# A change to a kernel

A Trainium2 kernel in raw Bass. Each change is traced through the code before it is run; then its result is given, and at the end why.

## The inputs

From the reference program:

~~~python
kernel_name = 'mk_adaln_attn_ffn_d2_seqx_r8_2a09cc'
~~~

The reference program's inputs, by name, type and shape:

~~~text
x: float32 [32, 32, 256]
itok_B_1_198: int32 [32]
itok_B_0_7: int32 [32]
cond_1: float32 [32, 1]
itok_Bx257_0_4111: int32 [32, 257]
itok_B_37_3939: int32 [32]
L0_cond_weights: float32 [200, 32, 32]
L0_attn_ln_g: float32 [256]
L0_attn_ln_b: float32 [256]
L0_attn_Wq: float32 [256, 256]
L0_attn_bq: float32 [256]
L0_attn_Wk: float32 [256, 256]
L0_attn_bk: float32 [256]
L0_attn_Wv: float32 [256, 256]
L0_attn_bv: float32 [256]
L0_attn_Wo: float32 [256, 256]
L0_attn_bo: float32 [256]
L0_cond2_Wg: float32 [256, 1024]
L0_cond2_Wu: float32 [256, 1024]
L0_cond2_Wd: float32 [1024, 256]
L0_cond2_Ag: float32 [8, 256, 16]
L0_cond2_Bg: float32 [8, 16, 1024]
L0_cond2_Au: float32 [8, 256, 16]
L0_cond2_Bu: float32 [8, 16, 1024]
L0_cond2_Ad: float32 [8, 1024, 16]
L0_cond2_Bd: float32 [8, 16, 256]
L0_ffn_w_gate: float32 [1024, 256]
L0_ffn_w_up: float32 [1024, 256]
L0_ffn_w_down: float32 [256, 1024]
L1_cond_Wq: float32 [256, 256]
L1_cond_Wk: float32 [256, 256]
L1_cond_Wv: float32 [256, 256]
L1_cond_Wo: float32 [256, 256]
L1_attn_Wq: float32 [256, 256]
L1_attn_Wk: float32 [256, 256]
L1_attn_Wv: float32 [256, 256]
L1_attn_Wo: float32 [256, 256]
L1_attn_bank_weights: float32 [16, 4]
L1_attn_memories: float32 [4, 16, 16, 16]
L1_attn_memory_norms: float32 [4, 16, 16]
L1_cond2_Wq: float32 [256, 256]
L1_cond2_Wk: float32 [128, 256]
L1_cond2_Wv: float32 [128, 256]
L1_cond2_Wo: float32 [256, 256]
L1_cond2_q_norm_scale: float32 [32]
L1_cond2_k_norm_scale: float32 [32]
L1_cond2_k_blocks: float32 [4112, 4, 16, 32]
L1_cond2_v_blocks: float32 [4112, 4, 16, 32]
L1_ffn_Wr: float32 [16, 256]
L1_ffn_bias: float32 [16]
L1_ffn_Wg: float32 [16, 256, 128]
L1_ffn_Wu: float32 [16, 256, 128]
L1_ffn_Wd: float32 [16, 128, 256]
L1_ffn_sWg: float32 [256, 128]
L1_ffn_sWu: float32 [256, 128]
L1_ffn_sWd: float32 [128, 256]
~~~

## The kernel

This version passes the check below. Parts that the changes do not touch are left out, as marked.

~~~python
import itertools
from contextlib import ExitStack
import numpy as np
import concourse.bass as bass
from concourse import mybir
F32 = mybir.dt.float32
F32R = mybir.dt.float32r
I32 = mybir.dt.int32
U32 = mybir.dt.uint32
ALU = mybir.AluOpType
ACT = mybir.ActivationFunctionType
AXX = mybir.AxisListType.X
# ... lines 13 to 16 left out
NT = T // P
# ... lines 18 to 82 left out
def layout(i):
# ... lines 84 to 87 left out
    f["mix_table"] = i["L0_cond_weights"].reshape(-1, 32)
# ... lines 89 to 161 left out
def program(nc, small_at, x_tok_d, x_feat_d, mix_table, small_d, ints_d, wA_d, wB_d, wF_d, wG_d, wL_d, wP_d,
# ... lines 163 to 167 left out
    with ExitStack() as ctx:
        sems = {}
        def sem(name):
            if name not in sems:
                sems[name] = ctx.enter_context(nc.semaphore(name))
            return sems[name]
# ... lines 174 to 208 left out
        mix_w = cut(work, 12288, 256).rearrange("p (g f) -> p g f", g=NT)
# ... lines 210 to 220 left out
        mix_rows = int_buf(NT)
# ... lines 222 to 262 left out
        class Attention:
# ... lines 264 to 273 left out
            def wait(self, engine, name, count):
                engine.wait_ge(self.s(name), count + (0 if self.biased else ATT_TOTAL[name]))
# ... lines 276 to 561 left out
        class Gated:
# ... lines 563 to 589 left out
            def count(self, name, n):
                for layer in self.earlier:
                    n += (4 if name in ("out", "x_hi", "x_lo") else
                          layer.n_splits if name in ("gu_hi", "gu_lo", "dn_hi", "dn_lo") else
                          0 if name in ("z_done", "z_ready", "z_hi", "z_lo", "zd_ready", "sum_done") else layer.n_units)
                return n
            def wait(self, engine, name, n):
                engine.wait_ge(self.s(name), self.count(name, n))
# ... lines 598 to 1525 left out
        def after(n, t=work, top=[r0 + 704]):
# ... lines 1527 to 1530 left out
        before = after(P)
# ... lines 1532 to 1537 left out
        rows_of = [rows_both[:, c] for c in range(2)]
# ... lines 1539 to 1723 left out
                done(tt(place[:, g], place[:, g], over, ALU.add))
                yield
            else:
                done(tt(second_delta, ahead[1], known, ALU.subtract))
                settled()
                done(tt(later, later, over_experts(second_delta), ALU.mult))
                settled()
                done(tt(place[:, g], place[:, g], later, ALU.add))
            settled()
            done(tt(own, place[:, g].unsqueeze(1).to_broadcast([P, 2, 4, NE]), pick[:, :, g], ALU.mult))
            yield
            settled()
            done(reduce(placef[:, :, g], own, AXX, ALU.add))
            yield
            settled()
            nc.vector.tensor_copy(placei[:, :, g], placef[:, :, g]).then_inc(sem("route_place"), 1)
            state["route_step"] = step[0]
        def route_vector(dve):
            for c in range(2):
                nc.vector.tensor_copy(rows_of[c][:, :, D + 1].bitcast(I32), token_id[:, c * NT:(c + 1) * NT])\
                    .then_inc(sem("route_step1"), 1)
            for c in range(2):
                nc.vector.tensor_tensor(rows_of[c][:, 0:4, D], rst[:, 0:4, c], rst[:, 0:4, 4], ALU.mult)\
                    .then_inc(sem("route_step1"), 1)
            for _ in state["first_half"]:
                pass
            for _ in route_half(dve, 1):
                pass
        def over_vector(dve):
            tt, ts = nc.vector.tensor_tensor, nc.vector.tensor_scalar
            step = [state["route_step"]]
            def link(ins):
                ins.then_inc(sem("route_step1"), 1)
                step[0] += 1
                dve.wait_ge(sem("route_step1"), step[0])
            by_tile = lambda a: a.unsqueeze(1).to_broadcast([P, NOVER, NE])
            number = ebase[:, 0:NOVER].unsqueeze(2).to_broadcast([P, NOVER, NE])
            link(tt(tiles[1], tiles[1], tiles[0], ALU.subtract))
            link(nc.vector.scalar_tensor_tensor(ahead[1], ahead[1], upto[0][:, NE - 1:NE], ahead[0], ALU.add, ALU.subtract))
            link(nc.vector.scalar_tensor_tensor(upto[1], tiles[1], float(P), ahead[1], ALU.mult, ALU.add))
            yield
            link(tt(over_oh, by_tile(ahead[0]), number, ALU.is_le))
            yield
            for edge, sign in ((upto[0], ALU.subtract), (ahead[1], ALU.add), (upto[1], ALU.subtract)):
                link(tt(over_b, by_tile(edge), number, ALU.is_le))
                link(tt(over_oh, over_oh, over_b, sign))
                yield
            link(tt(over_t, over_oh, by_tile(const("e16")), ALU.mult))
            yield
            link(nc.vector.tensor_reduce(jw, over_t, AXX, ALU.add))
            link(ts(jw, jw, float(P), const("slot_at"), ALU.mult, ALU.add))
            nc.vector.tensor_copy(over_w, jw).then_inc(sem("route_place"), 1)
        PIECES = (slice(0, 1), slice(1, 6), slice(6, NE), slice(NE, N_TILE))
        def tile_x(t):
            return x_tile[:, t, :]
        def tile_w(t):
            return w_low[:, t, :] if t < LOW else w_high[:, t - LOW, :] if t < NE else w_over[t - NE]
        def experts_tensor(pe):
            def turn(t):
                pe.wait_ge(sem(f"x_read{sum(t >= piece.start for piece in PIECES) - 1}"), 16)
                if t >= 2:
                    pe.wait_ge(sem("tile_x"), t - 1)
                for k in range(KC):
                    tr = nc.tensor.transpose(ps[:, 6 + t % 2, k * P:(k + 1) * P], tile_x(t)[:, k * P:(k + 1) * P], ident)
                tr.then_inc(sem("tile_turned"), 1)
            def gate_up(t):
                pe.wait_ge(sem("tile_x"), t + 1)
                if t >= NE:
                    pe.wait_ge(sem(f"w_over{(t - NE) % 3}"), 16 * ((t - NE) // 3 + 1))
                if t >= 2:
                    pe.wait_ge(sem("tile_h"), t - 1)
                for m in range(2):
                    for k in range(KC):
                        mm = nc.tensor.matmul(ps[:, t % 2, m * P:(m + 1) * P], tile_w(t)[:, (2 * m + k) * P:(2 * m + k + 1) * P],
                                              x_turned[:, t % 2, k * P:(k + 1) * P], start=(k == 0), stop=(k == KC - 1))
                mm.then_inc(sem("tile_gu"), 1)
            def down(t):
                pe.wait_ge(sem("tile_h"), t + 1)
                if t >= 2:
                    pe.wait_ge(sem("tile_y"), t - 1)
# ... lines 1804 to 1814 stand in the diff
                    down(t - 2)
            for q in range(4):
                pe.wait_ge(sem("chosen_sum"), q + 1)
                for k in range(KC):
                    for g in (2 * q, 2 * q + 1):
                        tr = nc.tensor.transpose(ps[:, 2 * q + k, (g % 2) * P:(g % 2 + 1) * P], chosen[:, g, 0, k * P:(k + 1) * P],
                                                 ident)
                tr.then_inc(sem("chosen_turned"), 1)
        def experts_vector(dve):
            def keep_x(t):
                dve.wait_ge(sem("tile_turned"), t + 1)
                if t >= 2:
                    dve.wait_ge(sem("tile_gu"), t - 1)
                nc.vector.tensor_copy(x_turned[:, t % 2, :], ps[:, 6 + t % 2, 0:D]).then_inc(sem("tile_x"), 1)
            def hidden(t):
                dve.wait_ge(sem("tile_act"), t + 1)
                if t >= 2:
                    dve.wait_ge(sem("tile_down"), t - 1)
                nc.vector.tensor_tensor(unit_h[:, t % 2, :], ps[:, t % 2, P:2 * P], unit[:, t % 2, :], ALU.mult)\
                    .then_inc(sem("tile_h"), 1)
            for t in range(N_TILE + 1):
                if t < N_TILE:
                    keep_x(t)
                if t >= 1:
                    hidden(t - 1)
            for q in range(5):
                if q < 4:
                    g = slice(2 * q, 2 * q + 2)
                    dve.wait_ge(sem(f"chosen{q}"), 16)
                    nc.vector.tensor_tensor(chosen[:, g, 0], chosen[:, g, 0], chosen[:, g, 1], ALU.add).then_inc(sem("chosen_sum"), 1)
                if q >= 1:
                    h = q - 1
                    dve.wait_ge(sem("chosen_turned"), h + 1)
                    to = xT[:, :, h * D:(h + 1) * D]
                    nc.vector.tensor_tensor(to, ps[:, 2 * h:2 * h + 2, 0:D], to, ALU.add).then_inc(sem("ffn_out"), 1)
        def experts_scalar(act):
            for t in range(N_TILE + 1):
                if t < N_TILE:
                    act.wait_ge(sem("tile_gu"), t + 1)
                    if t >= 2:
                        act.wait_ge(sem("tile_h"), t - 1)
                    nc.scalar.activation(unit[:, t % 2, :], ps[:, t % 2, 0:P], ACT.Silu).then_inc(sem("tile_act"), 1)
                if t >= 1:
# ... lines 1858 to 1864 stand in the diff
                        .then_inc(sem("tile_y"), 1)
        def send_half(pool, h):
            if h == 0:
# ... lines 1868 to 1880 stand in the diff
            for t in range(N_TILE):
                pool.wait_ge(sem("tile_y"), t + 1)
                send(chosen_d, by(tile_x(t)[:, D + 1:ROW]), y_tile[:, t % 8, :], None, bounds_check=2 * T - 1, oob_is_err=False)\
                    .then_inc(sem(f"y_sent{t // 4 % 2}"), 16)
        def route_exponents(act, h):
            g = slice(4 * h, 4 * h + 4)
            act.wait_ge(sem(f"route_step{h}"), ROUTE_SHIFTED[h])
            nc.scalar.activation(prb[:, g], prb[:, g], ACT.Exp).then_inc(sem("route_exp"), 1)
            nc.scalar.activation(rst[:, g, 0:2], rst[:, g, 0:2], ACT.Exp).then_inc(sem("route_exp"), 1)
        def keep_rows(act, b):
            act.wait_ge(sem("rows_made"), b + 1)
            for c in range(2):
                nc.scalar.activation(rows_of[c][:, 2 * b:2 * b + 2, 0:D],
                                     ps[:, ROW_BANK[b], :].rearrange("p (g f) -> p g f", g=2), ACT.Copy)\
                    .then_inc(sem("rows_kept"), 1)
        def route_scalar(act):
            keep_rows(act, 1)
            route_exponents(act, 1)
            keep_rows(act, 2)
            keep_rows(act, 3)
        att_a = Attention(xnT, 0, ("mix_out", 0), ("ld_wA", 16), True, xT)
        att_b = Attention(xT, 2048, ("ffn_out", 4), ("ld_late", 48), False, None)
        att_b.first_wait = fold_query
        att_b.beside_tensor = lambda pe, c: lin_query(pe, 0, c)
        att_b.beside_vector = lin_first_vector
        att_b.beside_scalar = lin_first_scalar
        def weights(base, *shapes):
            got = []
            for k, n in shapes:
                got.append(cut(wbig, base, k * n).rearrange("p (k n) -> p k n", k=k))
                base += k * n
            return got
        ag, au, wguA, wdA, bd = weights(0, (KC, P), (KC, P), (2 * KC + 2, HID), (HID // P, D + P), (1, D))
        wguB, wdB = weights(wF_d.shape[1], (2 * KC, HID), (HID // P, D))
        shared = w_high[:, NE - LOW, :]
        wguE, wdE = [shared[:, a:a + n * w].rearrange("p (k n) -> p k n", k=n) for a, n, w in ((0, 2 * KC, P), (2 * D, 1, D))]
        lora = {"first": [ag, au], "down_second": bd[:, 0, :]}
        state = {}
        def prep_vector(first):
            def run(dve, i):
                if "prep" not in state:
                    state["prep"] = prep_run(dve)
                state["prep"](PREP[first + i])
            return run
        def prep_tensor(pe, i):
            if i != SPREAD_UNIT:
                return
            pe.wait_ge(sem("prep_step"), N_SPREAD)
            nc.tensor.transpose(ps[:, 3, 0:B], krow[:, 0:P], ident[0:B, 0:B])
            nc.tensor.matmul(ps[:, 3, B:NGT], last32.rearrange("p q j -> p (q j)"), row("seqdiv"), start=True, stop=True)
            nc.tensor.matmul(ps[:, 3, 64:64 + 3 * B * NWR], row("ones"), spread.rearrange("p k b s -> p (k b s)"),
                             start=True, stop=True).then_inc(sem("prep_spread"), 1)
        def angles_scalar(act, i):
            if i != 15:
                return
            act.wait_ge(sem("prep_step"), N_PREP)
            nc.scalar.activation(sinb.rearrange("p g f -> p (g f)"), ang[:, :], ACT.Sin).then_inc(sem("rope_ready"), 1)
            nc.scalar.activation(cosb.rearrange("p g f -> p (g f)"), angc[:, :], ACT.Sin).then_inc(sem("rope_ready"), 1)
            lin_coef_scalar(act)
        def gather(dst, table, rows, bound=None):
            return nc.gpsimd.indirect_dma_start(
                dst, None, table, bass.IndirectOffsetOnAxis(ap=rows.bitcast(U32), axis=0),
                **({} if bound is None else {"bounds_check": bound, "oob_is_err": False}))
        def cached_rows(pool, i):
            if i == 0:
                pool.wait_ge(sem("ffn_z_done"), 4)
                pool.wait_ge(sem("prep_step"), N_SPREAD + 3)
            for t in range(i * B // UNITS, (i + 1) * B // UNITS):
                gather(kv[:, t, :], cache, key_rowi[:, t:t + 1]).then_inc(sem("cached"), 16)
        ffn_a = Gated([], xT, wguA, wdA, HID // P, ("att_out", 0), "ld_wF", ("att_pv_done", NT), ("att_pv_done", NT),
                      lora=lora, out_to=yT, extra_tensor=prep_tensor, extra_vector=prep_vector(0))
        ffn_b = Gated([ffn_a], yT, wguB, wdB, HID // P, ("ffn_out", 0), "ld_wG", ("ffn_up_done", 15), ("ffn_down_done", 15),
                      add=True, out_to=xT, extra_vector=prep_vector(UNITS), extra_scalar=angles_scalar, extra_gpsimd=cached_rows)
        ffn_a.following, ffn_b.early = ffn_b, 1
        moe = Gated([ffn_a, ffn_b], None, None, wdE, 1, None, "ld_wE", None, None)
        SHARED_BANK, SUM_BANK = ((7, LOGIT_BANK), (3, 2)), ((0, 1), (4, 5))
        def shared_tensor(pe):
            gu = shared_gu.rearrange("p (k m j) -> p k m j", k=KC, m=2)
            def gate_up(n):
                for m in range(2):
                    if SHARED_BANK[n][m] == LOGIT_BANK:
                        pe.wait_ge(sem("route_step1"), ROUTE_BIASED[1])
                    if SHARED_BANK[n][m] == 2:
                        pe.wait_ge(sem("route_place"), 2)
                    for k in range(KC):
                        mm = nc.tensor.matmul(ps[:, SHARED_BANK[n][m], :], gu[:, k, m, :], oT[:, k, n * HALF:(n + 1) * HALF],
                                              start=(k == 0), stop=(k == KC - 1))
                    mm.then_inc(sem("ffn_gate_done" if m == 0 else "ffn_up_done"), 1)
            def down(n):
                moe.wait(pe, "h_ready", n + 1)
                for oc in range(KC):
# ... lines 1972 to 1981 stand in the diff
            next(over)
            next(over)
            for n in range(2):
                moe.wait(dve, "up_done", n + 1)
                moe.wait(dve, "act_ready", n + 1)
                nc.vector.tensor_tensor(hid[:, n, :], ps[:, SHARED_BANK[n][1], :], gated[:, n, :], ALU.mult)\
                    .then_inc(sem("ffn_h_ready"), 1)
                next(over)
                next(over)
            for n in range(2):
                moe.wait(dve, "down_done", n + 1)
                for oc in range(KC):
                    to = xT[:, oc, n * HALF:(n + 1) * HALF]
                    nc.vector.tensor_tensor(to, ps[:, SUM_BANK[n][oc], :], to, ALU.add).then_inc(sem("ffn_out"), 1)
            for _ in over:
                pass
        def shared_scalar(act):
            for n in range(2):
                moe.wait(act, "gate_done", n + 1)
                nc.scalar.activation(gated[:, n, :], ps[:, SHARED_BANK[n][0], :], ACT.Silu).then_inc(sem("ffn_act_ready"), 1)
        block = ctx.enter_context(nc.Block())
        @block.sync
        def _(sp):
            sp.dma_start(ints[:, :], ints_d).then_inc(sem("ld_ints"), 16)
# ... lines 2006 to 2012 stand in the diff
            sp.dma_start(xT.rearrange("p c t -> p (c t)"), x_feat_d).then_inc(sem("ld_x_feat"), 16)
            n = wF_d.shape[1]
            pieces = 3
            cuts = [n * i // pieces for i in range(pieces + 1)]
            for i in range(pieces):
                sp.wait_ge(sem("att_scores_done"), i + 1)
                sp.dma_start(wbig[:, cuts[i]:cuts[i + 1]], wF_d[:, cuts[i]:cuts[i + 1]]).then_inc(sem("ld_wF"), 16)
            sp.wait_ge(sem("att_scores_done"), 4)
            sp.dma_start(wbig[:, n:n + wG_d.shape[1]], wG_d).then_inc(sem("ld_wG"), 16)
            sp.dma_start(wmid[:, 2048:4096], wB_d).then_inc(sem("ld_late"), 16)
            sp.dma_start(wmid[:, 4096:4096 + wL_d.shape[1]], wL_d).then_inc(sem("ld_late"), 16)
            sp.dma_start(wrt[:, :], wR_d).then_inc(sem("ld_late"), 16)
            sp.wait_ge(sem("att_out"), ATT_TOTAL["out"])
            sp.dma_start(sorted_d.rearrange("(t p) f -> p t f", p=P),
                         blank.unsqueeze(1).to_broadcast([P, N_TILE, ROW])).then_inc(sem("sorted_blank"), 16)
            sp.wait_ge(sem("ffn_out"), 8)
            sp.dma_start(wpage, wP_d).then_inc(sem("ld_wP"), 16)
            sp.dma_start(shared_gu, wE_d[NE * P:(NE + 1) * P, 0:2 * D]).then_inc(sem("ld_wP"), 16)
            for n in range(2):
                sp.wait_ge(sem("page_rot"), n + 1)
                sp.wait_ge(sem("page_v_raw"), n + 1)
                sp.dma_start(new_kv[n * HALF:(n + 1) * HALF, :].rearrange("(g p) f -> p g f", p=P),
                             newkv[:, 4 * n:4 * n + 4, :]).then_inc(sem("page_new"), 16)
            sp.wait_ge(sem("lin_scaled"), 16)
            sp.wait_ge(sem("lin_mem"), 4)
            sp.wait_ge(sem("overlay1"), 16 * 10)
# ... lines 2039 to 2045 stand in the diff
            sp.wait_ge(sem("route_place"), 3)
            sp.wait_ge(sem("ffn_out"), moe.count("out", 4))
            for j in range(NOVER):
                if j >= 3:
                    sp.wait_ge(sem(f"w_over{j % 3}"), 16 * (j // 3))
                row = nc.sync.value_load(over_w[0:1, j:j + 1], min_val=0, max_val=NE * P)
                sp.dma_start(w_over[j], wE_d[bass.ds(row, P), :]).then_inc(sem(f"w_over{j % 3}"), 16)
            sp.wait_ge(sem("y_sent0"), 16 * 16)
            sp.wait_ge(sem("y_sent1"), 16 * 15)
            for q in range(4):
                sp.dma_start(chosen[:, 2 * q:2 * q + 2].rearrange("p g c f -> p g (c f)"),
                             chosen_d.rearrange("(g p c) f -> p g (c f)", c=2, p=P)[:, 2 * q:2 * q + 2])\
                    .then_inc(sem(f"chosen{q}"), 16)
            for q in range(4):
                sp.wait_ge(sem("ffn_out"), moe.count("out", 4 + q + 1))
                sp.dma_start(out.rearrange("(c p) t -> p c t", p=P)[:, :, q * D:(q + 1) * D],
                             xT[:, :, q * D:(q + 1) * D]).then_inc(sem("stored"), 16)
            sp.wait_ge(sem("stored"), 64)
        @block.gpsimd
# ... lines 2065 to 2071 stand in the diff
            pool.wait_ge(sem("ffn_down_done"), ffn_b.count("down_done", 16))
            nc.gpsimd.memset(vpar.rearrange("p g a h d -> p (g a h d)"), 0.0).then_inc(sem("zeroed"), 1)
            nc.gpsimd.memset(pdiag.rearrange("p r h q -> p (r h q)"), 0.0).then_inc(sem("zeroed"), 1)
            pool.wait_ge(sem("cached"), 16 * B)
            att_b.gpsimd(pool)
            pool.wait_ge(sem("att_pv_done"), 2 * NT)
            nc.gpsimd.tensor_tensor(token_low, const("token").unsqueeze(1).to_broadcast([P, 3, P]),
                                    const("quad")[:, 0:3].unsqueeze(2).to_broadcast([P, 3, P]), ALU.mult)\
                .then_inc(sem("page_token"), 1)
            nc.gpsimd.tensor_tensor(token_high, const("token"), const("quad")[:, 3:4].to_broadcast([P, P]), ALU.mult)\
                .then_inc(sem("page_token"), 1)
            pool.wait_ge(sem("prep_step"), N_PREP)
            order = [t for q4 in range(B // 4) for t in [B + q4] + list(range(4 * q4, 4 * q4 + 4))]
            pool.wait_ge(sem("page_new"), 32)
            pool.wait_ge(sem("page_rot"), 2)
            for n, t in enumerate(order):
                q4 = n // 5
                if q4 >= 4 and n % 5 == 0:
                    pool.wait_ge(sem(f"overlay{q4 % 4}"), 16 * 5)
                gather(kv[:, t, :], new_kv, new_rowi[:, t:t + 1], T - 1).then_inc(sem(f"overlay{q4 % 4}"), 16)
            send_half(pool, 0)
            send_half(pool, 1)
            experts_gpsimd(pool)
        @block.scalar
        def _(act):
            act.wait_ge(sem("masks"), 1)
            z = zeros.unsqueeze(1).to_broadcast([P, 8, 512])
            nc.scalar.activation(vpar.rearrange("p g a h d -> p g (a h d)"), z, ACT.Copy).then_inc(sem("zeroed"), 1)
            nc.scalar.activation(pdiag.rearrange("p r h q -> p (r h q)").rearrange("p (k x) -> p k x", k=8), z, ACT.Copy)\
                .then_inc(sem("zeroed"), 1)
            for h in range(2):
                act.wait_ge(sem("mix_var"), h + 1)
                nc.scalar.activation(rstd[:, 4 * h:4 * h + 4], rstd[:, 4 * h:4 * h + 4], ACT.Sqrt)\
                    .then_inc(sem("mix_sqrt"), 1)
            att_a.scalar(act)
            ffn_a.scalar(act)
            ffn_b.scalar(act)
            act.wait_ge(sem("ffn_down_done"), ffn_b.count("down_done", 16))
            att_b.scalar(act)
            lin_scalar(act)
            page_scalar(act)
            route_scalar(act)
            shared_scalar(act)
            experts_scalar(act)
        @block.vector
        def _(dve):
            nc.vector.memset(zeros, 0.0).then_inc(sem("masks"), 1)
            dve.wait_ge(sem("ld_ints"), 16)
            nc.vector.scalar_tensor_tensor(mix_rows, ints[:, 0:NT], 32.0, ints[:, ints_d.shape[1] - NT:ints_d.shape[1]],
                                           ALU.mult, ALU.add).then_inc(sem("mix_rows"), 1)
            dve.wait_ge(sem("ld_early"), 16)
            nc.vector.tensor_scalar(admask[:, :], ints[:, 2 * NT:2 * NT + B], const("adapter"), None, ALU.is_equal)\
                .then_inc(sem("masks"), 1)
            nc.vector.memset(blank[:, 0:D + 1], 0.0).then_inc(sem("masks"), 1)
            nc.vector.tensor_copy(blank[:, D + 1:ROW].bitcast(I32), no_token).then_inc(sem("masks"), 1)
            nc.vector.tensor_scalar(temps[:, :], const("temp"), 4.0, 0.25, ALU.min, ALU.mult).then_inc(sem("masks"), 1)
            def mix_moments(pair):
                dve.wait_ge(sem("mixed"), 2 * pair + 2)
                for g in (2 * pair, 2 * pair + 1):
                    nc.vector.bn_stats(stats[:, g, :], ps[:, pair, (g % 2) * D:(g % 2 + 1) * D]).then_inc(sem("mix_moments"), 1)
                for g in (2 * pair, 2 * pair + 1):
                    dve.wait_ge(sem("mix_moments"), 4 * pair + g % 2 + 1)
                    nc.vector.bn_aggr(meanvar[:, g, :], stats[:, g, :]).then_inc(sem("mix_moments"), 1)
            def mix_normalize(h):
                q = slice(4 * h, 4 * h + 4)
                dve.wait_ge(sem("mix_moments"), 8 * h + 8)
                nc.vector.tensor_scalar(rstd[:, q], meanvar[:, q, 1], 1e-5, None, ALU.add).then_inc(sem("mix_var"), 1)
                dve.wait_ge(sem("mix_sqrt"), h + 1)
                nc.vector.reciprocal(rstd[:, q], rstd[:, q]).then_inc(sem("mix_rstd"), 1)
                dve.wait_ge(sem("mix_rstd"), h + 1)
                for g in range(4 * h, 4 * h + 4):
                    nc.vector.tensor_scalar(xn_tok[:, g, :], ps[:, g // 2, (g % 2) * D:(g % 2 + 1) * D],
                                            meanvar[:, g, 0:1], rstd[:, g:g + 1], ALU.subtract, ALU.mult)\
                        .then_inc(sem("mix_norm"), 1)
            def mix_affine(h):
                for c in range(KC):
                    dve.wait_ge(sem("mix_turned"), 2 * h + c + 1)
                    nc.vector.tensor_scalar(xnT[:, c, h * HALF:(h + 1) * HALF], ps[:, 4 + 2 * c + h, :],
                                            const("ln_g")[:, c:c + 1], const("ln_b")[:, c:c + 1], ALU.mult, ALU.add)\
                        .then_inc(sem("mix_out"), 1)
            mix_moments(0)
            mix_moments(1)
            mix_normalize(0)
            mix_moments(2)
            mix_affine(0)
            mix_moments(3)
            mix_normalize(1)
            mix_affine(1)
            att_a.vector(dve)
            dve.wait_ge(sem("masks"), 5)
            ffn_a.vector(dve)
            ffn_b.vector(dve)
            lin_coef(dve)
            keep_fold(dve)
            att_b.vector(dve)
            lin_vector(dve)
            page_vector(dve)
            route_vector(dve)
            shared_vector(dve)
            experts_vector(dve)
        @block.tensor
# ... lines 2173 to 2179 stand in the diff
                                          start=True, stop=True)
                mm.then_inc(sem("mixed"), 1)
            def mix_turn(h):
                for c in range(KC):
                    for g in range(4 * h, 4 * h + 4):
                        pe.wait_ge(sem("mix_norm"), g + 1)
                        tr = nc.tensor.transpose(ps[:, 4 + 2 * c + h, (g % 4) * P:(g % 4 + 1) * P],
                                                 xn_tok[:, g, c * P:(c + 1) * P], ident)
                    tr.then_inc(sem("mix_turned"), 1)
            for g in range(6):
                mix(g)
            pe.wait_ge(sem("ld_early"), 16)
            mix_turn(0)
            mix(6)
            mix(7)
            att_a.second_input = lambda: mix_turn(1)
            att_a.tensor(pe)
            ffn_a.tensor(pe)
            ffn_b.tensor(pe)
            att_b.tensor(pe)
            lin_tensor(pe)
            page_tensor(pe)
            route_tensor(pe)
            shared_tensor(pe)
            experts_tensor(pe)
def kernel(**inputs):
    import concourse.bacc as _bacc
    from concourse.bass_utils import run_bass_kernel_spmd as _run
    nc = _bacc.Bacc("TRN2", target_bir_lowering=False, num_devices=1)
    arrays, args = {}, []
    packed, small_at = layout({k: np.asarray(v) for k, v in inputs.items()})
    for name in ("x_tok", "x_feat", "mix_table", "small", "ints", "wA", "wB", "wF", "wG", "wL", "wP", "cache", "wR", "wE"):
        a = np.ascontiguousarray(packed[name])
        arrays[f"in_{name}_dram"] = a
        args.append(nc.dram_tensor(f"in_{name}_dram", a.shape, mybir.dt.from_np(a.dtype), kind="ExternalInput").ap())
    args.append(nc.dram_tensor("out_0_dram", (D, T), F32, kind="ExternalOutput").ap())
    program(nc, small_at, *args)
    r = _run(nc, [arrays], core_ids=[0])
    return r.results[0]["out_0_dram"].T.reshape(B, S, D)
~~~

## The check

Each version is built for the chip and then run in the instruction-level simulator with its race detector on. The run must end, and the outputs must be finite and agree with the reference within bounds. A version can fail by a data race, a semaphore race, a deadlock, NaN or inf, wrong values, a read of memory that it has not written, or a refusal by the build. The simulator fills memory that was never written with NaN and refuses most reads of bytes that still belong to an earlier tile.

## Change 1, to the kernel above

~~~diff
--- before.py
+++ after.py
@@ -1804,11 +1804,12 @@
                 nc.tensor.matmul(ps[:, 4 + t % 2, 0:D], unit_h[:, t % 2, :], tile_w(t)[:, 2 * D:3 * D], start=True, stop=True)\
                     .then_inc(sem("tile_down"), 1)
             pe.wait_ge(sem("ffn_h_ready"), moe.count("h_ready", 2))
-            pe.wait_ge(sem("ffn_out"), moe.count("out", 4))
-            pe.wait_ge(sem("ld_wE_low"), 16)
             for t in range(N_TILE + 2):
                 if t < N_TILE:
                     turn(t)
+                if t == 1:
+                    pe.wait_ge(sem("ffn_out"), moe.count("out", 4))
+                    pe.wait_ge(sem("ld_wE_low"), 16)
                 if 1 <= t <= N_TILE:
                     gate_up(t - 1)
                 if t >= 2:
@@ -1858,7 +1859,9 @@
                     u = t - 1
                     act.wait_ge(sem("tile_down"), u + 1)
                     if u == 0:
-                        act.wait_ge(sem("sent"), 16 * 2 * NT)
+                        act.wait_ge(sem("rows_moved0"), 32 + 16 * 8)
+                        act.wait_ge(sem("rows_moved1"), 32 + 16 * 4)
+                        act.wait_ge(sem("rows_moved2"), 32 + 16 * 4)
                     if u >= 8 and u % 4 == 0:
                         act.wait_ge(sem(f"y_sent{u // 4 % 2}"), 64 * (u // 8))
                     nc.scalar.activation(y_tile[:, u % 8, :], ps[:, 4 + u % 2, 0:D], ACT.Copy, scale=tile_x(u)[:, D:D + 1])\
@@ -1868,13 +1871,15 @@
                 pool.wait_ge(sem("sorted_blank"), 16)
                 pool.wait_ge(sem("route_step1"), 4)
             pool.wait_ge(sem("route_place"), h + 1)
+            n = 8 * h
             for b in (2 * h, 2 * h + 1):
                 for c in range(2):
                     pool.wait_ge(sem("rows_kept"), 2 * b + c + 1)
                     for g in (2 * b, 2 * b + 1):
                         nc.gpsimd.indirect_dma_start(
                             sorted_d, bass.IndirectOffsetOnAxis(ap=placei[:, c, g:g + 1].bitcast(U32), axis=0),
-                            rows_of[c][:, g, :], None).then_inc(sem("sent"), 16)
+                            rows_of[c][:, g, :], None).then_inc(sem(f"rows_moved{(n >= 8) + (n >= 12)}"), 16)
+                        n += 1
         def experts_gpsimd(pool):
             send = nc.gpsimd.indirect_dma_start
             by = lambda rows: bass.IndirectOffsetOnAxis(ap=rows.bitcast(U32), axis=0)
@@ -1972,10 +1977,13 @@
                     mm = nc.tensor.matmul(ps[:, SUM_BANK[n][oc], :], wdE[:, 0, oc * P:(oc + 1) * P], hid[:, n, :], start=True, stop=True)
                 mm.then_inc(sem("ffn_down_done"), 1)
             gate_up(0)
+            pe.wait_ge(sem("rows_moved0"), 32 + 16 * 8)
             gate_up(1)
             pe.wait_ge(sem("rows_kept"), 8)
             pe.wait_ge(sem("ld_wE"), 16)
+            pe.wait_ge(sem("rows_moved1"), 32 + 16 * 4)
             down(0)
+            pe.wait_ge(sem("rows_moved2"), 32 + 16 * 4)
             down(1)
         def shared_vector(dve):
             over = over_vector(dve)
@@ -2006,7 +2014,7 @@
             sp.dma_start(x_tok.rearrange("p g f -> p (g f)"), x_tok_d).then_inc(sem("ld_x_tok"), 16)
             sp.dma_start(small[:, 0:n_early], small_d[:, 0:n_early]).then_inc(sem("ld_early"), 16)
             for pair in range(NT // 2):
-                sp.wait_ge(sem(f"mix_gather{pair}"), 32)
+                sp.wait_ge(sem(f"rows_moved{pair}"), 32)
                 if pair == 1:
                     sp.dma_start(wmid[:, 0:2048], wA_d).then_inc(sem("ld_wA"), 16)
             sp.dma_start(small[:, n_early:], small_d[:, n_early:]).then_inc(sem("ld_small"), 16)
@@ -2039,7 +2047,9 @@
             by_expert = wE_d.rearrange("(e p) f -> p e f", p=P)
             sp.dma_start(w_high, by_expert[:, LOW:NE + 1, :]).then_inc(sem("ld_wE"), 16)
             sp.dma_start(w_low, by_expert[:, 0:LOW, :]).then_inc(sem("ld_wE_low"), 16)
-            sp.wait_ge(sem("sent"), 16 * 2 * NT)
+            sp.wait_ge(sem("rows_moved0"), 32 + 16 * 8)
+            sp.wait_ge(sem("rows_moved1"), 32 + 16 * 4)
+            sp.wait_ge(sem("rows_moved2"), 32 + 16 * 4)
             sp.wait_ge(sem("page_pv"), B // 4)
             for n, t in enumerate(PIECES):
                 sp.dma_start(x_tile[:, t, :], sorted_d.rearrange("(t p) f -> p t f", p=P)[:, t, :]).then_inc(sem(f"x_read{n}"), 16)
@@ -2065,7 +2075,7 @@
         def _(pool):
             pool.wait_ge(sem("mix_rows"), 1)
             for g in range(NT):
-                gather(mix_w[:, g, :], mix_table, mix_rows[:, g:g + 1]).then_inc(sem(f"mix_gather{g // 2}"), 16)
+                gather(mix_w[:, g, :], mix_table, mix_rows[:, g:g + 1]).then_inc(sem(f"rows_moved{g // 2}"), 16)
             att_a.gpsimd(pool)
             ffn_a.gpsimd(pool)
             ffn_b.gpsimd(pool)
@@ -2173,7 +2183,7 @@
         def _(pe):
             pe.wait_ge(sem("ld_x_tok"), 16)
             def mix(g):
-                pe.wait_ge(sem(f"mix_gather{g // 2}"), 32)
+                pe.wait_ge(sem(f"rows_moved{g // 2}"), 32)
                 for j in range(4):
                     q = slice(32 * j, 32 * j + 32)
                     mm = nc.tensor.matmul(ps[q, g // 2, (g % 2) * D:(g % 2 + 1) * D], mix_w[q, g, :], x_tok[q, g, :],
~~~

### Trace

1. The hunks in order.
- experts_tensor: the waits on `ffn_out` and `ld_wE_low` move from before the loop to t == 1, after `turn(1)` and before `gate_up(0)`. Touches PSUM banks 6, 7, 0 and x_tile.
- experts_scalar: at u == 0 the `sent` wait becomes three waits, rows_moved0 at 160, rows_moved1 at 96, rows_moved2 at 96.
- send_half: a counter n starts at 8*h and picks rows_moved0, 1 or 2.
- shared_tensor: three PE waits on those semaphores, around `gate_up(1)`, `down(0)` and `down(1)`.
- sync: `mix_gather{pair}` becomes `rows_moved{pair}`; `sent` becomes the three waits.
- gpsimd and PE mix: the `mix_gather` names become `rows_moved`.

2. Counts of the scatter semaphores. For h = 0, n starts at 0; b = 0,1, c = 0,1, two g each, so n runs 0 to 7. `(n >= 8) + (n >= 12)` is 0 every time: 8 increments of 16 on rows_moved0. For h = 1, n starts at 8: n = 8..11 gives index 1 (b = 2), n = 12..15 gives index 2 (b = 3), 4 increments each. The mix gathers add 2 x 16 = 32 to each of rows_moved0..3 (g // 2 for g = 0..7). Finals are 160, 96, 96 and 32. The waits are 32+128, 32+64, 32+64. They match, and 16 scatters equal the old 16*2*NT with NT = 8. The f-string index is an int because bool sums are ints. Closed.

3. Can a wait at 32 be met by a scatter instead of a mix gather? rows_moved0 gets two gathers before anything else. For a scatter to run, pool needs `sorted_blank` at 16, whose DMA the sync queue issues after its loop `sp.wait_ge(sem(f"rows_moved{pair}"), 32)` over all four pairs. So every gather has fully landed, and the sync waits have passed, before a scatter starts. The PE waits in mix(g) feed mix_turn and everything after it; scatters need `rows_kept`, which needs `rows_made` from later PE work. Those waits are therefore behind too. The Trainium skill's page on DMA warns that two in-flight DMAs on one semaphore make intermediate counts meaningless; here each wait is for the total of all increments issued up to that phase. So 32 means both gathers, and 160 or 96 means everything. No different set of increments can reach those values.

4. Do the new PE waits close a cycle? The first stands between `gate_up(0)` and `gate_up(1)`. It needs send_half(0): `sorted_blank`, `route_step1` at 4, `route_place` at 1, and `rows_kept` up to 2*1+1+1 = 4.
- `rows_kept`: ACT runs keep_rows(1), route_exponents(1), keep_rows(2), keep_rows(3) in route_scalar, ahead of shared_scalar. They wait on `rows_made` to 4. The PE producer body is left out, but printed `pe.wait_ge(sem("rows_kept"), 8)` follows gate_up(1), and neither gate_up nor the lines between make rows, so all four are issued before gate_up(0).
- `route_place` 1 and 2 come from DVE, before shared_vector. The passing gate_up(1) already blocks at m = 1 on `route_place` 2, having issued only its m = 0 matmuls, whose increment is consumed by shared_scalar, behind route_scalar. route_vector precedes any consumer of `up_done`. Thus no route step needs gate_up(1).
- Pool reaches send_half after its overlay gathers; these wait on `page_new`, `page_rot` and their own `overlay` semaphores, with page work earlier on PE, ACT and DVE.

5. The waits before `down(0)` and `down(1)` need send_half(1): `route_place` 2 and `rows_kept` 8, both of which PE has already waited on or is about to reach. Pool does not wait on anything from down. Sync, before issuing the x_tile reads, waits on these scatters and page_pv, then on `route_place` 3 and `ffn_out`. `route_place` 3 is the DVE copy of over_w, after both `ffn_out` sums, which need down. The new waits before down need only scatters, which need no `route_place` 3. No cycle.

6. Does turn(0) or turn(1), now ahead of `ffn_out`, overwrite a bank still read? turn(0) writes bank 6, turn(1) bank 7. SUM_BANK is (0,1) and (4,5); the outstanding DVE sums read only those. Bank 7 holds gate n = 0, read by the ACT Silu that raises act_ready; DVE waits on act_ready before the hid product, and PE still waits `ffn_h_ready` at moe.count("h_ready", 2). LOGIT_BANK holds up n = 0, read by the same hid product. Its value is left out; whether it is 6 or not, all route, page and ROW_BANK readers lie behind: ACT row copies by `rows_kept` 8, DVE reads by being earlier in its queue than h_ready. ScalarE and VectorE are strict FIFO by the Trainium skill's TensorE page.

7. Do the remaining over_vector steps between h_ready and `ffn_out` read bank 6 or 7? Their operands are over_b, over_oh, over_t, ahead, upto, `number` (a view of ebase) and `const("e16")`. There are 6 yields; 2 + 2 + 2 nexts consume them, leaving the jw reduction after the sums. That tail was never covered by the `ffn_out` wait. `tt(tiles[1], tiles[1], tiles[0])` takes two such tensors, which the PSUM page disallows from PSUM, so this family reads as SBUF work; the exact allocations are left out.

8. Does gate_up(0) still have its guards? At t = 1: turn(1), then `ffn_out` and `ld_wE_low`, then gate_up(0) into bank 0 with w_low. Bank 0 is read by the sum for n = 0, oc 0, so the wait precedes it. down(0) comes at t = 2 into bank 4, also after. gate_up(1) at t = 2, bank 1, likewise. Every use of w_low and of banks 0, 1, 4, 5 stays behind.

9. Does DVE's keep_x(0) lose an order? It waits on tile_turned 1, which formerly implied `ffn_out`. keep_x follows the sums in the same DVE queue, and the sums themselves wait on down_done 2, so PE's reads of hid and wdE have finished. The sums write xT and read banks 0, 1, 4, 5; keep_x reads bank 6 and writes x_turned. Only x_turned overlapping xT would matter, and xT carries the live output through the same phase, so it cannot.

10. turn(0) reads x_tile[0] after `x_read0` at 16, and turn(1) after `x_read1`, as t = 1 makes the sum 2. These reads are issued by sync after all scatters and do not wait for PE's `ffn_out`, so no hang at t = 0. The `tile_turned` count and `tile_x` waits for t >= 2 are untouched.

11. ACT's u == 0 wait protects y_tile against the scatters' sources. The three totals cover all 16 scatters, and none is later incremented. Old names `sent` and `mix_gather` vanish from every printed line; left-out lines cannot be judged.

12. The riskiest new access is the transpose into banks 6 and 7 ahead of `ffn_out`, closed by `pe.wait_ge(sem("ffn_h_ready"), moe.count("h_ready", 2))`. Next is the semaphore reuse, closed by the sync loop before `sorted_blank`. No fault is found; a pass is forecast.

Verdict before the run: it passes the check (chance of passing: 88 in 100).

### Result

The version passed the check.

## Why change 1 passed

A near version failed with a semaphore race:

~~~text
SemaphoreRace: PE (I-6638) waits for semaphore $126 sent >= 128, which can be met by Pool (I-848) (incremented it to 16), Pool (I-851) (incremented it to 32), Pool (I-855) (incremented it to 48), Pool (I-858) (incremented it to 64), Pool (I-862) (incremented it to 80), Pool (I-865) (incremented it to 96), Pool (I-869) (incremented it to 112), Pool (I-872) (incremented it to 128) and also by Pool (I-855) (incremented it to 48), Pool (I-858) (incremented it to 64), Pool (I-862) (incremented it to 80), Pool (I-865) (incremented it to 96), Pool (I-869) (incremented it to 112), Pool (I-872) (incremented it to 128), Pool (I-877) (incremented it to 144), Pool (I-880) (incremented it to 160): on har [cut]
~~~

From that version to this one (the hunks that bear on the fault; 4 others are left out):

~~~diff
--- before.py
+++ after.py
@@ -1870,4 +1872,5 @@
                 pool.wait_ge(sem("route_step1"), 4)
             pool.wait_ge(sem("route_place"), h + 1)
+            n = 8 * h
             for b in (2 * h, 2 * h + 1):
                 for c in range(2):
@@ -1876,5 +1879,6 @@
                         nc.gpsimd.indirect_dma_start(
                             sorted_d, bass.IndirectOffsetOnAxis(ap=placei[:, c, g:g + 1].bitcast(U32), axis=0),
-                            rows_of[c][:, g, :], None).then_inc(sem("sent"), 16)
+                            rows_of[c][:, g, :], None).then_inc(sem(f"rows_moved{(n >= 8) + (n >= 12)}"), 16)
+                        n += 1
         def experts_gpsimd(pool):
             send = nc.gpsimd.indirect_dma_start
@@ -1974,11 +1978,11 @@
                 mm.then_inc(sem("ffn_down_done"), 1)
             gate_up(0)
-            pe.wait_ge(sem("sent"), 16 * 8)
+            pe.wait_ge(sem("rows_moved0"), 32 + 16 * 8)
             gate_up(1)
             pe.wait_ge(sem("rows_kept"), 8)
             pe.wait_ge(sem("ld_wE"), 16)
-            pe.wait_ge(sem("sent"), 16 * 12)
+            pe.wait_ge(sem("rows_moved1"), 32 + 16 * 4)
             down(0)
-            pe.wait_ge(sem("sent"), 16 * 15)
+            pe.wait_ge(sem("rows_moved2"), 32 + 16 * 4)
             down(1)
         def shared_vector(dve):
@@ -2011,5 +2015,5 @@
             sp.dma_start(small[:, 0:n_early], small_d[:, 0:n_early]).then_inc(sem("ld_early"), 16)
             for pair in range(NT // 2):
-                sp.wait_ge(sem(f"mix_gather{pair}"), 32)
+                sp.wait_ge(sem(f"rows_moved{pair}"), 32)
                 if pair == 1:
                     sp.dma_start(wmid[:, 0:2048], wA_d).then_inc(sem("ld_wA"), 16)
~~~

The riskiest place is a PE wait in the middle of the scatters. The near version had one semaphore for all sixteen scatters and waited `pe.wait_ge(sem("sent"), 16 * 8)`. Its message lists two sets of eight increments that can meet 128: Pool I-848 to I-872, or a set without I-848 and I-851 that takes in I-877 and I-880. DMAs finish independently, so later scatters can fill the count of earlier ones; the Trainium skill's DMA page says the same of DMAs in flight that share a semaphore.

The line that keeps this version right is `.then_inc(sem(f"rows_moved{(n >= 8) + (n >= 12)}"), 16)`. With `n = 8 * h`, scatters 0 to 7 go to rows_moved0, 8 to 11 to rows_moved1 and 12 to 15 to rows_moved2. Each PE wait then asks for a total, 32 + 128 = 160 or 32 + 64 = 96, which only all the increments of that semaphore can reach.

The reuse of the gathers' semaphores holds because sync waits `rows_moved{pair}` at 32 before it issues the `sorted_blank` DMA, and `send_half` waits for that DMA before its first scatter. So no scatter can stand in for a gather at 32.

On a chip. No chip run of this version is shown, and a pass in the simulator leaves that open.

The trace in hindsight. The forecast was right. Steps 2 and 3 decided it: the group totals 160, 96 and 96, and the sync loop ahead of `sorted_blank`. Step 7's count holds: over_vector has six yields, so the sixth `next` ends at the yield after the `over_t` multiply; the reduction, the `ts` and the copy to over_w follow the sums. Step 5 puts sync's order loosely: the waits on `route_place` 3 and `ffn_out` come after the x_tile reads are issued, as step 10 needs. Steps 6 and 7 rested on unprinted bank values and allocations, step 4 partly on unprinted page and row work. The pass settles, for the simulator, the doubts about deadlock and about banks 6 and 7.

To carry over. When a wait is placed partway through a run of DMAs that share a semaphore, check that it asks for the total of every increment that can be in flight beside those it counts; where semaphores are reused, check that every earlier wait has passed, or the increments it counts have landed, before the new increments can start.
